# A change to a kernel

A Trainium2 kernel in raw Bass for eight cores. Each change is traced through the code before it is run; then its result is given, and at the end why.

## The inputs

From the reference program:

~~~python
kernel_name = 'mk_sandwich_d1_jaxref_1024_bdba94'
def setup_inputs(seed: int = 0):
    np.random.seed(seed)
    _w = jnp.asarray
    def _L0_attn_setup():
        import jax, jax.numpy as jnp
        import numpy as np
        B, S, H = (8, 2048, 1024)
        key = jax.random.key(seed)
        k1, k2, k3 = jax.random.split(key, 3)
        x = jax.random.normal(k1, (B, S, H), dtype=jnp.float32)
        W_qkv = jax.random.normal(k2, (3 * H, H), dtype=jnp.float32) / np.sqrt(H)
        W_out = jax.random.normal(k3, (H, H), dtype=jnp.float32) / np.sqrt(H)
        return {'x': x, 'W_qkv': W_qkv, 'W_out': W_out}
    _L0_attn_in = _L0_attn_setup()
    def _L0_ffn_setup():
        import jax, jax.numpy as jnp
        import numpy as np
        NUM_EXPERTS = 8
        TOP_K = 2
        key = jax.random.key(seed)
        ks = jax.random.split(key, 4)
        B, S, H, F = (4, 4096, 1024, 4096)
        x = jax.random.normal(ks[0], (B, S, H), dtype=jnp.float32)
        router_w = jax.random.normal(ks[1], (H, NUM_EXPERTS), dtype=jnp.float32) * 0.02
        w1 = jax.random.normal(ks[2], (H, F), dtype=jnp.float32) * 0.02
        b1 = jnp.zeros((F,), dtype=jnp.float32)
        w2 = jax.random.normal(ks[3], (F, H), dtype=jnp.float32) * 0.02
        b2 = jnp.zeros((H,), dtype=jnp.float32)
        return {'x': x, 'router_w': router_w, 'w1': w1, 'b1': b1, 'w2': w2, 'b2': b2}
    _L0_ffn_in = _L0_ffn_setup()
    _d = {
        "L0_attn_x": _L0_attn_in["x"],
        "L0_attn_W_qkv": _L0_attn_in["W_qkv"],
        "L0_attn_W_out": _L0_attn_in["W_out"],
        "L0_ffn_router_w": _L0_ffn_in["router_w"],
        "L0_ffn_w1": _L0_ffn_in["w1"],
        "L0_ffn_b1": _L0_ffn_in["b1"],
        "L0_ffn_w2": _L0_ffn_in["w2"],
        "L0_ffn_b2": _L0_ffn_in["b2"],
    }
    _x0 = _d["L0_attn_x"]
    _d["L0_attn_x"] = jax.random.normal(jax.random.fold_in(jax.random.key(seed), 1), (4, 4096, 1024), dtype=_x0.dtype)
    del _x0
    return _d
~~~

## The kernel

This version passes the check below.

~~~python
import numpy as np
import ml_dtypes
import concourse.bass as bass
import concourse.mybir as mybir
from concourse.bass_utils import run_bass_kernel_spmd
F32 = mybir.dt.float32
BF16 = mybir.dt.bfloat16
AF = mybir.ActivationFunctionType
ALU = mybir.AluOpType
AX = mybir.AxisListType.X
H = 1024
HC = 8
TQ = 2048
NQT = 16
NQG = 4
TKV = 4096
NKT = 32
FF = 4096
NFC = 32
NTP = 18
ENGINES = ("sync", "gpsimd", "vector", "scalar", "tensor")
SEM_OF = {"vector": "vS", "scalar": "sS", "tensor": "tS", "gpsimd": "gS"}
RING = {"sync": ("ySy", 16), "gpsimd": ("yGp", 24)}
SEM_NAMES = (["vS", "sS", "tS", "gS"]
             + [f"ySy{i}" for i in range(16)]
             + [f"yGp{i}" for i in range(24)])
class Queues:
    def __init__(self):
        self.items = {e: [] for e in ENGINES}
        self.count = {n: 0 for n in SEM_NAMES}
        self.issued = {"sync": 0, "gpsimd": 0}
    def put(self, eng, fn, after=(), sig=True):
        name = SEM_OF[eng] if sig else None
        if sig:
            self.count[name] += 1
        self.items[eng].append((tuple(t for t in after if t), fn, name, 1))
        return (name, self.count[name]) if sig else None
    def dma(self, eng, fn, after=()):
        base, size = RING[eng]
        k = self.issued[eng]
        self.issued[eng] += 1
        name = f"{base}{k % size}"
        turn = [(name, self.count[name])] if self.count[name] else []
        self.count[name] += 16
        self.items[eng].append((tuple(t for t in after if t) + tuple(turn),
                                fn, name, 16))
        return (name, self.count[name])
    def now(self, eng):
        n = SEM_OF[eng]
        return (n, self.count[n]) if self.count[n] else None
    def emit(self, block, sems):
        for eng in ENGINES:
            def body(e, items=self.items[eng]):
                seen = {}
                for after, fn, name, inc in items:
                    for s, v in after:
                        if v > seen.get(s, 0):
                            e.wait_ge(sems[s], v)
                            seen[s] = v
                    ins = fn(e)
                    if name is not None:
                        ins.then_inc(sems[name], inc)
            getattr(block, eng)(body)
def build_program():
    nc = bass.Bass("TRN2", target_bir_lowering=False)
    def dram(name, shape, dt, kind="ExternalInput"):
        return nc.dram_tensor(name, shape, dt, kind=kind).ap()
    xo = dram("xo", [TQ, H], F32)
    xr = dram("xr", [TQ, H], F32)
    wq = dram("wq", [H, H], F32)
    wk = dram("wk", [H, H], F32)
    wv = dram("wv", [H, H], F32)
    wo = dram("wo", [H, H], F32)
    w1 = dram("w1", [H, FF], F32)
    w2 = dram("w2", [FF, H], F32)
    b1r = dram("b1r", [128, 32], F32)
    b2t = dram("b2t", [128, H], F32)
    rwr = dram("rwr", [128, 64], F32)
    idb = dram("idb", [128, 128], BF16)
    y = dram("y", [TQ, H], F32, "ExternalOutput")
    qs = dram("qs", [NQT, 128, H], BF16, "Internal")
    x2s = dram("x2s", [NQT, 128, H], F32, "Internal")
    xns = dram("xns", [TQ, H], BF16, "Internal")
    Q = Queues()
    V = lambda fn, after=(), sig=True: Q.put("vector", fn, after, sig)
    A = lambda fn, after=(), sig=True: Q.put("scalar", fn, after, sig)
    G = lambda fn, after=(), sig=True: Q.put("gpsimd", fn, after, sig)
    DS = lambda o, i, after=(): Q.dma(
        "sync", lambda e, o=o, i=i: e.dma_start(o, i), after)
    DG = lambda o, i, after=(): Q.dma(
        "gpsimd", lambda e, o=o, i=i: e.dma_start(o, i), after)
    DT = lambda o, i, after=(): Q.dma(
        "sync", lambda e, o=o, i=i: e.dma_start_transpose(o, i), after)
    def MM(o, l, m, first, last, after=(), sig=False):
        return Q.put("tensor", lambda e, o=o, l=l, m=m, f=first, s=last:
                     e.matmul(o, l, m, start=f, stop=s), after, sig)
    def TP(o, i, after=(), sig=False):
        return Q.put("tensor", lambda e, o=o, i=i:
                     e.transpose(o, i, ident[:, :]), after, sig)
    KB = 1024
    arena = nc.alloc_sbuf_tensor("arena", [128, 212800], mybir.dt.uint8)
    base = nc.sbuf_base - 212800
    def at(name, cols, dt, off):
        return nc.alloc_sbuf_tensor_at(name, [128, cols], dt,
                                       offset=base + off)
    R1, R2 = 0, 64 * KB
    T1, T2, AM, BM = 128 * KB, 144 * KB, 160 * KB, 176 * KB
    ST, QT, SM = 192 * KB, 200 * KB, 204 * KB
    xnT = at("xnT", HC * TKV, BF16, R1)
    w1b = at("w1b", HC * FF, BF16, R1)
    xn = at("xn", NKT * H, BF16, R2)
    w2b = at("w2b", NFC * H, BF16, R2)
    wqb = at("wqb", HC * H, BF16, T1)
    wkb = at("wkb", HC * H, BF16, T2)
    wvb = at("wvb", HC * H, BF16, T1)
    wob = at("wob", HC * H, BF16, T2)
    am = at("am", HC * H, BF16, AM)
    bm = at("bm", HC * H, BF16, BM)
    qst = [at(f"qst{n}", 4 * H, BF16, o)
           for n, o in enumerate((ST, BM, BM + 8 * KB))]
    pb = [at(f"pb{p}", TKV, BF16, T1 + p * 8 * KB) for p in range(2)]
    pT = [at(f"pT{p}", NKT * 128, BF16, T2 + p * 8 * KB) for p in range(2)]
    xf = [at(f"xf{p}", H, F32, AM + p * 4 * KB) for p in range(3)]
    xnb = [at(f"xnb{p}", H, BF16, AM + 12 * KB + p * 2 * KB) for p in range(2)]
    ub = [at(f"ub{p}", H, BF16, ST + p * 2 * KB) for p in range(2)]
    uT = [at(f"uT{p}", H, BF16, ST + 4 * KB + p * 2 * KB) for p in range(2)]
    qt = [at(f"qt{p}", H, BF16, QT + p * 2 * KB) for p in range(2)]
    x2T = [at(f"x2T{p}", HC * 512, BF16, T1 + p * 8 * KB) for p in range(2)]
    h1 = [at("h1a", 16 * 512, BF16, T2), at("h1b", 16 * 512, BF16, BM)]
    x2r = [at(f"x2r{p}", H, F32, AM + p * 4 * KB) for p in range(2)]
    yt = [at(f"yt{p}", H, F32, AM + 8 * KB + p * 4 * KB) for p in range(2)]
    b2b = at("b2b", H, F32, ST)
    small = [SM]
    def sm(name, cols, dt=F32):
        t = at(name, cols, dt, small[0])
        small[0] += (cols * (4 if dt is F32 else 2) + 31) // 32 * 32
        assert small[0] <= 212800
        return t
    ident = sm("ident", 128, BF16)
    eps = sm("eps", 1)
    mhalf = sm("mhalf", 1)
    b1f = sm("b1f", 32)
    rwb = sm("rwb", 64, BF16)
    st = sm("st", 4 * 12)
    mva = sm("mva", 2 * NKT)
    rsa = sm("rsa", NKT)
    nma = sm("nma", NKT)
    nmx = sm("nmx", 8)
    lsm = sm("lsm", 8)
    esm = sm("esm", 8)
    cfs = sm("cfs", 8)
    lws = sm("lws", 8)
    nmi = sm("nmi", 2)
    lsu = sm("lsu", 2)
    lin = sm("lin", 2)
    st1 = sm("st1", 2 * 12)
    st2 = sm("st2", 2 * 12)
    mv1 = sm("mv1", 2 * 2)
    mv2 = sm("mv2", 2 * 2)
    rs1 = sm("rs1", 2)
    rs2 = sm("rs2", 2)
    nm1 = sm("nm1", 2)
    nm2 = sm("nm2", 2)
    rl = sm("rl", 32)
    rmx = sm("rmx", 4)
    rex = sm("rex", 32)
    rsu = sm("rsu", 4)
    rt8 = sm("rt8", 32)
    rw4 = sm("rw4", 8)
    sc = sm("sc", 2 * 4)
    s2 = sm("s2", 2 * 4)
    ve = sm("ve", 2)
    sr = sm("sr", 2)
    pAll = nc.alloc_psum_tensor("pAll", [128, 4096], F32)
    bank = [pAll[:, b * 512:(b + 1) * 512] for b in range(8)]
    pair = [pAll[:, b * 1024:(b + 1) * 1024] for b in range(4)]
    tbank = [pAll[:, b * 512:(b + 1) * 512].bitcast(BF16) for b in range(8)]
    t_eps = V(lambda e: e.memset(eps[:, :], 1e-5))
    t_mh = V(lambda e: e.memset(mhalf[:, :], -0.5))
    t_tab = A(lambda e: e.activation(rex[:, 0:1], eps[:, 0:1], AF.Ln),
              [t_eps])
    t_q, t_k, t_x = [], [[], []], []
    def fetch_x(t):
        src = xo if t < NQT else xr
        row = (t % NQT) * 128
        t_x.append(DG(xn[:, t * H:(t + 1) * H], src[row:row + 128, :]))
    t_id = DS(ident[:, :], idb[:, :])
    t_b1 = DS(b1f[:, :], b1r[:, :])
    for c in range(HC):
        row = slice(c * 128, (c + 1) * 128)
        t_q.append(DG(wqb[:, c * H:(c + 1) * H], wq[row, :]))
        t_k[0].append(DG(wkb[:, c * H:c * H + 512], wk[row, 0:512]))
    for c in range(HC):
        row = slice(c * 128, (c + 1) * 128)
        t_k[1].append(DG(wkb[:, c * H + 512:(c + 1) * H], wk[row, 512:H]))
        if c == 3:
            fetch_x(0)
    for t in range(1, NQT):
        fetch_x(t)
    t_xT = [None] * NKT
    def keys(t):
        return xnT[:, t * H:(t + 1) * H].rearrange("p (c k) -> p c k", c=HC)
    def keys4(t, c, n=4):
        return xnT[:, t * H:(t + n) * H].rearrange(
            "p (t c k) -> p c t k", t=n, c=HC)[:, c]
    t_ln = [None] * NKT
    t_rs = {}
    units = [[t] for t in range(8)] + [[t, t + 1] for t in range(8, NKT, 2)]
    def columns(u, buf):
        t = units[u]
        return buf[:, t[0]:t[-1] + 1]
    def moments(u):
        t = units[u]
        return mva[:, 2 * t[0]:2 * t[-1] + 2].rearrange("p (t k) -> p t k",
                                                        k=2)
    def stats_x(u):
        agg = []
        for t in units[u]:
            s = (t % 4) * 12
            xt = xn[:, t * H:(t + 1) * H]
            a = V(lambda e, s=s, xt=xt: e.bn_stats(st[:, s:s + 6],
                                                   xt[:, 0:512]), [t_x[t]])
            b = V(lambda e, s=s, xt=xt: e.bn_stats(st[:, s + 6:s + 12],
                                                   xt[:, 512:1024]))
            agg.append(V(lambda e, s=s, t=t: e.bn_aggr(
                mva[:, 2 * t:2 * t + 2], st[:, s:s + 12]), [a, b]))
        mv, r = moments(u), columns(u, rsa)
        a = A(lambda e: e.activation(r, mv[:, :, 1], AF.Ln, bias=eps[:, 0:1]),
              agg + [t_eps])
        t_rs[u] = A(lambda e: e.activation(r, r, AF.Exp, scale=-0.5), [a])
    def apply_x(u):
        mv, r, m = moments(u), columns(u, rsa), columns(u, nma)
        a = V(lambda e: e.scalar_tensor_tensor(m, mv[:, :, 0], -1.0, r,
                                               ALU.mult, ALU.mult), [t_rs[u]])
        for t in units[u]:
            xt = xn[:, t * H:(t + 1) * H]
            t_ln[t] = V(lambda e, xt=xt, t=t: e.tensor_scalar(
                xt, xt, rsa[:, t:t + 1], nma[:, t:t + 1], ALU.mult, ALU.add),
                [a])
            if t >= NTP:
                t_xT[t] = DT(keys(t), xt, [t_ln[t]])
    units_done = [0]
    applied = [0]
    def norm_apply():
        if applied[0] < units_done[0]:
            apply_x(applied[0])
            applied[0] += 1
    def norm_next():
        u = units_done[0]
        stats_x(u)
        if applied[0] < u:
            norm_apply()
        units_done[0] += 1
    free = {}
    def transpose_x(t):
        b = 6 + t % 2
        for j in range(HC):
            tok = TP(tbank[b][:, j * 128:(j + 1) * 128],
                     xn[:, t * H + j * 128:t * H + (j + 1) * 128],
                     [t_ln[t], t_id, free[b]] if j == 0 else (), j == HC - 1)
        dst = keys(t)
        src = tbank[b].rearrange("p (c t) -> p c t", c=HC)
        t_xT[t] = free[b] = A(lambda e: e.copy(dst, src), [tok])
    t_am = [[None] * HC, [None] * HC]
    def am_part(i, half, c, b, aft):
        return MM(bank[b], wqb[:, c * H + i * 128:c * H + (i + 1) * 128],
                  wkb[:, c * H + half * 512:c * H + (half + 1) * 512],
                  c == 0, c == HC - 1, aft, c == HC - 1)
    def am_out(i, half, b, done):
        o = am[:, i * H + half * 512:i * H + (half + 1) * 512]
        if half == 1 or i % 2 == 0:
            t = A(lambda e: e.mul(o, bank[b], 0.03125), [done])
        else:
            t = V(lambda e: e.tensor_scalar(o, bank[b], 0.03125, None,
                                            ALU.mult), [done])
        t_am[half][i] = free[b] = t
    for c in range(HC):
        for i in range(HC):
            tok = am_part(i, 0, c, i, [t_q[c], t_k[0][c]] if i == 0 else ())
            if c == HC - 1:
                am_out(i, 0, i, tok)
    norm_next()
    for c in range(HC):
        for i in range(4):
            aft = [t_k[1][c]] if i == 0 else []
            if c == 0:
                aft.append(free[i])
            tok = am_part(i, 1, c, i, aft)
            if c == HC - 1:
                am_out(i, 1, i, tok)
    norm_apply()
    for i in range(4, HC):
        b = i if i < 6 else i - 6
        for c in range(HC):
            tok = am_part(i, 1, c, b, [free[b]] if c == 0 else ())
        if i == 4:
            transpose_x(0)
            norm_next()
            am_out(i, 1, b, tok)
        elif i == 5:
            am_out(i, 1, b, tok)
            norm_next()
        elif i == 6:
            am_out(i, 1, b, tok)
            transpose_x(1)
        else:
            norm_next()
            norm_apply()
            am_out(i, 1, b, tok)
    t_amm = tok
    t_v, t_o = [], []
    for c in range(0, HC, 2):
        t_v.append(DG(
            wvb[:, c * H:(c + 2) * H].rearrange("p (c o) -> p c o", c=2),
            wv[c * 128:(c + 2) * 128, :].rearrange("(c p) o -> p c o", p=128),
            [t_amm]))
        t_o.append(DG(
            wob[:, c * H:(c + 2) * H].rearrange("p (c o) -> p c o", c=2),
            wo[c * 128:(c + 2) * 128, :].rearrange("(c p) o -> p c o", p=128),
            [t_amm]))
    for t in range(NQT, NKT):
        fetch_x(t)
    t_rw = DG(rwb[:, :], rwr[:, :])
    t_qt, t_s = {}, {}
    def load_q(i):
        t_qt[i] = DS(qt[i % 2][:, :], qs[i],
                     [t_qs[i], t_s.get((i - 2, 3))])
    t_qs = [None] * NQT
    rot = [2]
    def next_free():
        b = rot[0] % 6
        rot[0] += 1
        return b
    def q_part(g, j, b, t0, n):
        for i in range(HC):
            aft = []
            if i == 0:
                aft = t_xT[4 * g + t0:4 * g + t0 + n]
                if t0 == 0:
                    aft.append(free[b])
            if g == 0 and t0 == 0 and j % 4 == 0:
                aft.append(t_am[j // 4][i])
            tok = MM(bank[b][:, t0 * 128:(t0 + n) * 128],
                     am[:, i * H + j * 128:i * H + (j + 1) * 128],
                     keys4(4 * g + t0, i, n),
                     i == 0, i == HC - 1, aft, i == HC - 1)
        return tok
    def q_out(g, j, b, tok, toks):
        o = qst[g % 3][:, :].rearrange("p (k j t) -> p k j t", k=4,
                                       j=HC)[:, :, j]
        s = bank[b].rearrange("p (k t) -> p k t", k=4)
        war = t_qs[4 * (g - 3)] if g >= 3 else None
        free[b] = A(lambda e: e.copy(o, s), [tok, war])
        toks.append(free[b])
    def store_q(g, toks):
        d = DS(qs[4 * g:4 * g + 4].rearrange("k p f -> p k f"),
               qst[g % 3][:, :].rearrange("p (k f) -> p k f", k=4), toks)
        for k in range(4):
            t_qs[4 * g + k] = d
    t_bm = []
    def form_b(n):
        hc, half = n // 2, n % 2
        b = next_free()
        for c in range(HC):
            aft = [free[b]] if c == 0 else []
            if n == 0:
                aft += [t_v[c // 2], t_o[c // 2]]
            tok = MM(bank[b], wvb[:, c * H + hc * 128:c * H + (hc + 1) * 128],
                     wob[:, c * H + half * 512:c * H + (half + 1) * 512],
                     c == 0, c == HC - 1, aft, c == HC - 1)
        o = bm[:, hc * H + half * 512:hc * H + (half + 1) * 512]
        free[b] = A(lambda e: e.copy(o, bank[b]), [tok, t_qs[4], t_qs[8]])
        t_bm.append(free[b])
    norm_at = {0: (4, 5, 6), 1: (0, 3, 6), 3: (4, 7)}
    for g in range(NQG):
        toks = []
        if g == 0:
            three = [next_free() for j in range(3)]
            q_part(0, 0, three[0], 0, 2)
            transpose_x(2)
            transpose_x(3)
            norm_next()
            q_part(0, 1, three[1], 0, 2)
            q_part(0, 2, three[2], 0, 2)
            for j, b in enumerate(three):
                q_out(0, j, b, q_part(0, j, b, 2, 2), toks)
            transpose_after = (2, 4, 5, 6)
            norm_next()
            transpose_x(4)
        else:
            transpose_after = (0, 2, 4, 6)
        if g == 2:
            norm_apply()
        for j in range(3 if g == 0 else 0, HC):
            if j in norm_at.get(g, ()):
                norm_next()
            b = next_free()
            q_out(g, j, b, q_part(g, j, b, 0, 4), toks)
            if g < 3 and j in transpose_after:
                transpose_x(4 * (g + 1) + transpose_after.index(j))
        if g < 3:
            store_q(g, toks)
        if g == 1:
            load_q(0)
            load_q(1)
    rot[0] = 2
    for n in range(16):
        if n in (1, 4, 6, 8, 11, 13):
            norm_next()
        elif n == 14:
            norm_apply()
        form_b(n)
        if n in (1, 3):
            transpose_x(NQT + n // 2)
    t_bmm = Q.now("tensor")
    store_q(3, toks)
    t_xf = {}
    t_exp, t_cf, t_resc, t_pT = {}, {}, {}, {}
    t_rows = []
    t_ctx, t_ub, t_uT, t_out = {}, {}, {}, {}
    t_x2, t_x2s, t_xnb, t_xns = {}, {}, {}, {}
    t_rstd = {}
    pair_free = {}
    out_free = [free[6], free[7]]
    def load_x(i):
        t_xf[i] = DG(xf[i % 3][:, :], xo[i * 128:(i + 1) * 128, :],
                     [t_x2s.get(i - 3), t_xnb.get(i - 3), t_qs[NQT - 1]])
    def scores(i, c):
        p = i % 2
        wide = i in (1, NQT - 1) and c == 2
        pr = 3 if wide else c % 2
        aft = [t_qt[i]]
        if i == 0:
            aft += t_xT[8 * c:8 * c + 8]
        if i == 0 and c < 2:
            aft += [free[2 * pr], free[2 * pr + 1]]
        elif wide:
            aft += out_free
        else:
            aft.append(pair_free[pr])
        for j in range(HC):
            for hf in range(2):
                k = c * 1024 + hf * 512
                tok = MM(bank[2 * pr + hf], qt[p][:, j * 128:(j + 1) * 128],
                         keys4(k // 128, j),
                         j == 0, j == HC - 1,
                         aft if j == 0 and hf == 0 else (),
                         j == HC - 1 and hf == 1)
        t_s[(i, c)] = tok
        n = nmx[:, p * 4 + c:p * 4 + c + 1]
        mx = V(lambda e: e.tensor_reduce(n, pair[pr], AX, ALU.max,
                                         negate=True),
               [tok, t_cf.get(i - 2)])
        o = pb[p][:, c * 1024:(c + 1) * 1024]
        l = lsm[:, p * 4 + c:p * 4 + c + 1]
        pair_free[pr] = t_exp[(i, c)] = A(
            lambda e: e.activation(o, pair[pr], AF.Exp, bias=n, accum_out=l),
            [mx, t_bmm, t_cf.get(i - 2), t_pT.get(i - 2)])
        if wide:
            out_free[:] = [t_exp[(i, c)]]
    def softmax_tail(i):
        p = i % 2
        sl = slice(p * 4, p * 4 + 4)
        nm_, l_, e_, c_, w_ = (x[:, sl] for x in (nmx, lsm, esm, cfs, lws))
        mi, su, li = (x[:, p:p + 1] for x in (nmi, lsu, lin))
        a = V(lambda e: e.tensor_reduce(mi, nm_, AX, ALU.min),
              [t_exp[(i, 3)]])
        a = A(lambda e: e.activation(e_, nm_, AF.Exp, bias=mi, scale=-1.0),
              [a])
        a = V(lambda e: e.tensor_tensor(w_, e_, l_, ALU.mult), [a])
        a = V(lambda e: e.reduce_sum(su, w_, axis=AX), [a])
        a = V(lambda e: e.reciprocal(li, su), [a])
        t_cf[i] = V(lambda e: e.tensor_scalar(c_, e_, li, None, ALU.mult),
                    [a])
    def rescale(i):
        p = i % 2
        t_resc[i] = []
        for c in range(4):
            o = pb[p][:, c * 1024:(c + 1) * 1024]
            t_resc[i].append(V(lambda e, o=o, c=c: e.tensor_scalar(
                o, o, cfs[:, p * 4 + c:p * 4 + c + 1], None, ALU.mult),
                [t_cf[i]]))
    def transpose_p(i):
        p = i % 2
        t_pT[i] = DT(pT[p][:, :].rearrange("p (b q) -> p b q", q=128),
                     pb[p][:, :], t_resc[i] + [t_ctx.get(i - 2), t_bmm])
    def context(i):
        p = i % 2
        for kb in range(NKT):
            for hf in range(2):
                aft = []
                if hf == 0 and kb == 0:
                    aft = [t_pT[i], t_ub.get(i - 1)]
                    if i == 0:
                        aft += [free[4], free[5]]
                tok = MM(bank[4 + hf], pT[p][:, kb * 128:(kb + 1) * 128],
                         xn[:, kb * H + hf * 512:kb * H + (hf + 1) * 512],
                         kb == 0, kb == NKT - 1, aft,
                         hf == 1 and (kb == NKT - 1 or
                                      i == NQT - 1 and kb % 4 == 3))
                if i == NQT - 1 and hf == 1 and kb % 4 == 3:
                    t_rows.append(tok)
        t_ctx[i] = tok
    def copy_u(i):
        o = ub[i % 2][:, :]
        t_ub[i] = A(lambda e: e.copy(o, pair[2]),
                    [t_ctx[i], t_uT.get(i - 2), t_qs[NQT - 1]])
    def transpose_u(i):
        p = i % 2
        t_uT[i] = DT(uT[p][:, :].rearrange("p (b q) -> p b q", q=128),
                     ub[p][:, :], [t_ub[i], t_out.get(i - 2)])
    def out_proj(i):
        p = i % 2
        for j in range(HC):
            for hf in range(2):
                aft = []
                if j == 0 and hf == 0:
                    aft = [t_uT[i]] + out_free
                    if i == 0:
                        aft += t_bm
                tok = MM(bank[6 + hf], uT[p][:, j * 128:(j + 1) * 128],
                         bm[:, j * H + hf * 512:j * H + (hf + 1) * 512],
                         j == 0, j == HC - 1, aft, j == HC - 1 and hf == 1)
        t_out[i] = tok
    def rstd_gp(i, mv, r, after):
        p = i % 2
        a = V(lambda e: e.tensor_scalar(ve[:, p:p + 1],
                                        mv[:, 2 * p + 1:2 * p + 2], 1e-5,
                                        None, ALU.add), after)
        return G(lambda e: e.tensor_tensor(r, ve[:, p:p + 1], mhalf[:, :],
                                           ALU.pow), [a, t_mh])
    def norm_small(i, src, stt, mv, rs, nm, after):
        p = i % 2
        s = p * 12
        a = V(lambda e: e.bn_stats(stt[:, s:s + 6], src[:, 0:512]), after)
        b = V(lambda e: e.bn_stats(stt[:, s + 6:s + 12], src[:, 512:1024]))
        a = V(lambda e: e.bn_aggr(mv[:, 2 * p:2 * p + 2], stt[:, s:s + 12]),
              [a, b])
        r = rs[:, p:p + 1]
        if i >= NQT - 3:
            a = rstd_gp(i, mv, r, [a])
        else:
            a = A(lambda e: e.activation(r, mv[:, 2 * p + 1:2 * p + 2], AF.Ln,
                                         bias=eps[:, 0:1]), [a])
            a = A(lambda e: e.activation(r, r, AF.Exp, scale=-0.5), [a])
        return V(lambda e: e.scalar_tensor_tensor(
            nm[:, p:p + 1], mv[:, 2 * p:2 * p + 1], -1.0, r,
            ALU.mult, ALU.mult), [a])
    def finish_a(i):
        p = i % 2
        x = xf[i % 3][:, :]
        a = norm_small(i, pair[3], st1, mv1, rs1, nm1, [t_out[i]])
        if i >= NQT - 3:
            a = V(lambda e: e.tensor_scalar(x, x, nm1[:, p:p + 1], None,
                                            ALU.add), [a, t_xf[i]])
        else:
            a = A(lambda e: e.activation(x, x, AF.Identity,
                                         bias=nm1[:, p:p + 1]),
                  [a, t_xf[i]])
        t_x2[i] = V(lambda e: e.scalar_tensor_tensor(
            x, pair[3], rs1[:, p:p + 1], x, ALU.mult, ALU.add), [a])
        out_free[:] = [t_x2[i]]
        t_x2s[i] = DG(x2s[i], x, [t_x2[i]])
    def finish_b(i):
        p = i % 2
        x = xf[i % 3][:, :]
        o = xnb[p][:, :]
        a = norm_small(i, x, st2, mv2, rs2, nm2, [t_x2[i]])
        if i >= NQT - 3:
            t_xnb[i] = V(lambda e: e.tensor_scalar(
                o, x, rs2[:, p:p + 1], nm2[:, p:p + 1], ALU.mult, ALU.add),
                [a, t_xns.get(i - 2)])
        else:
            t_xnb[i] = A(lambda e: e.activation(
                o, x, AF.Identity, bias=nm2[:, p:p + 1],
                scale=rs2[:, p:p + 1]), [a, t_xns.get(i - 2)])
        t_xns[i] = DG(xns[i * 128:(i + 1) * 128, :], o, [t_xnb[i]])
    t_x2T, t_w1, t_w2, t_f1 = {}, [], [], {}
    def load_x2T(g):
        war = [t_pT[NQT - 2 + g]] + t_w2[5:6] if g < 2 else [t_f1[(g - 2, NFC - 1)]]
        t_x2T[g] = DT(x2T[g % 2][:, :].rearrange("p (c t) -> p c t", t=512),
                      xns[g * 512:(g + 1) * 512, :],
                      [t_xns[4 * g + k] for k in range(4)] + war)
    def load_w1(n, after):
        t_w1.append(DG(
            w1b[:, n * 4096:(n + 1) * 4096].rearrange(
                "p (c f) -> p c f", c=HC),
            w1[:, n * 512:(n + 1) * 512].rearrange("(c p) f -> p c f", p=128),
            [t_s[(NQT - 1, n // 2)], after]))
    def load_w2():
        for n in range(8):
            t_w2.append(DG(
                w2b[:, n * 4 * H:(n + 1) * 4 * H].rearrange(
                    "p (c o) -> p c o", c=4),
                w2[n * 512:(n + 1) * 512, :].rearrange("(c p) o -> p c o",
                                                       p=128),
                [t_rows[n]]))
    load_x(0)
    load_x(1)
    for c in range(4):
        scores(0, c)
    softmax_tail(0)
    rescale(0)
    transpose_p(0)
    for i in range(NQT - 3):
        if i >= 1:
            copy_u(i - 1)
            transpose_u(i - 1)
        scores(i + 1, 0)
        scores(i + 1, 1)
        scores(i + 1, 2)
        if i >= 1:
            out_proj(i - 1)
            finish_a(i - 1)
        scores(i + 1, 3)
        load_q(i + 2)
        if i >= 1:
            finish_b(i - 1)
        load_x(i + 2)
        softmax_tail(i + 1)
        rescale(i + 1)
        context(i)
        transpose_p(i + 1)
    t_h1, t_f2, t_y, t_ys, t_x2r, t_s2 = ({} for _ in range(6))
    f_free = {}
    o_free = {}
    t_b2 = None
    slot = [0]
    def next_bank():
        b = slot[0] % 4
        slot[0] += 1
        return b
    def ffn1(g, fc):
        b = next_bank()
        aft = [f_free[b], t_w1[fc // 4], t_x2T[g]]
        for j in range(HC):
            f = fc // 4 * 4096 + j * 512 + fc % 4 * 128
            tok = MM(bank[b], w1b[:, f:f + 128],
                     x2T[g % 2][:, j * 512:(j + 1) * 512],
                     j == 0, j == HC - 1, aft if j == 0 else (), j == HC - 1)
        t_f1[(g, fc)] = tok
        return lambda: gelu(g, fc, b, tok)
    def gelu(g, fc, b, tok):
        o = h1[fc // 16][:, (fc % 16) * 512:(fc % 16 + 1) * 512]
        war = []
        if g == 0:
            war = [t_ctx[NQT - 2] if fc < 8 else t_ctx[NQT - 1]
                   if fc < 16 else t_out[NQT - 1]]
        f_free[b] = t_h1[(g, fc)] = A(
            lambda e: e.activation(o, bank[b], AF.Gelu_apprx_tanh,
                                   bias=b1f[:, fc:fc + 1]),
            [tok, t_b1] + war)
    def router(g):
        q = g % 2
        b = next_bank()
        for k in range(4):
            for j in range(HC):
                tok = MM(bank[b][:, k * 8:(k + 1) * 8],
                         x2T[q][:, j * 512 + k * 128:j * 512 + (k + 1) * 128],
                         rwb[:, j * 8:(j + 1) * 8], j == 0, j == HC - 1,
                         [f_free[b], t_rw] if k == 0 and j == 0 else (),
                         k == 3 and j == HC - 1)
        v4 = lambda x: x.rearrange("p (t k) -> p t k", k=8)
        wide = lambda x: x.unsqueeze(2).to_broadcast([128, 4, 8])
        lg, ex = v4(rl[:, :]), v4(rex[:, :])
        a = V(lambda e: e.tensor_reduce(rmx[:, :], v4(bank[b][:, 0:32]), AX,
                                        ALU.max), [tok, t_s2.get(g - 1)])
        a = V(lambda e: e.tensor_tensor(lg, v4(bank[b][:, 0:32]),
                                        wide(rmx[:, :]), ALU.subtract), [a])
        f_free[b] = a
        a = A(lambda e: e.activation(rex[:, :], rl[:, :], AF.Exp),
              [a, t_tab])
        a = V(lambda e: e.tensor_reduce(rsu[:, :], ex, AX, ALU.add), [a])
        a = V(lambda e: e.reciprocal(rsu[:, :], rsu[:, :]), [a])
        a = V(lambda e: e.tensor_tensor(lg, ex, wide(rsu[:, :]), ALU.mult),
              [a])
        tops = []
        for k in range(4):
            tops.append(V(lambda e, k=k: e.max(rt8[:, k * 8:(k + 1) * 8],
                                               rl[:, k * 8:(k + 1) * 8]), [a]))
        t8 = v4(rt8[:, :])
        a = V(lambda e: e.tensor_tensor(rsu[:, :], t8[:, :, 0], t8[:, :, 1],
                                        ALU.add), tops)
        a = V(lambda e: e.reciprocal(rsu[:, :], rsu[:, :]), [a])
        a0 = V(lambda e: e.tensor_tensor(rw4[:, 0:4], t8[:, :, 0], rsu[:, :],
                                         ALU.mult), [a])
        a1 = V(lambda e: e.tensor_tensor(rw4[:, 4:8], t8[:, :, 1], rsu[:, :],
                                         ALU.mult), [a])
        s = sc[:, q * 4:(q + 1) * 4]
        z = s2[:, q * 4:(q + 1) * 4]
        a = V(lambda e: e.tensor_tensor(s, rw4[:, 0:4], rw4[:, 4:8], ALU.add),
              [a0, a1])
        t_s2[g] = V(lambda e: e.tensor_tensor(z, s, s, ALU.mult), [a])
    def ffn2_part(g, k, pr, fc, hf):
        aft = [t_h1[(g, fc)]]
        if g == 0:
            aft.append(t_w2[fc // 4])
        if fc == 0:
            aft.append(o_free.get(pr))
            if pr < 2:
                aft += [f_free[2 * pr], f_free[2 * pr + 1]]
        l = h1[fc // 16][:, (fc % 16) * 512 + k * 128:
                         (fc % 16) * 512 + (k + 1) * 128]
        return MM(bank[2 * pr + hf], l,
                  w2b[:, fc * H + hf * 512:fc * H + (hf + 1) * 512],
                  fc == 0, fc == NFC - 1, aft, fc == NFC - 1)
    def ffn2(g, ks, prs):
        for fc in range(NFC):
            for k, pr in zip(ks, prs):
                for hf in range(2):
                    t_f2[(4 * g + k, hf)] = ffn2_part(g, k, pr, fc, hf)
    def ffn2_last(cuts, banks):
        pieces = []
        for c0, c1, b in zip(cuts[:-1], cuts[1:], banks):
            o = bank[b][:, 0:c1 - c0]
            for fc in range(NFC):
                f = (fc % 16) * 512 + 384
                tok = MM(o, h1[fc // 16][:, f:f + 128],
                         w2b[:, fc * H + c0:fc * H + c1],
                         fc == 0, fc == NFC - 1,
                         [t_h1[(3, fc)], o_free[b // 2]], fc == NFC - 1)
            pieces.append((slice(c0, c1), o, tok))
        return pieces
    def load_x2r(t):
        war = [t_y.get(t - 2)]
        if t < 2:
            war += [t_x2s[13 + x] for x in range(3)] + [t_xnb[15]]
        t_x2r[t] = DG(x2r[t % 2][:, :], x2s[t], war + [t_x2s[t]])
    def finish_y(g, k, pr, pieces=None):
        t = 4 * g + k
        p = t % 2
        x, o = x2r[p], yt[p]
        sd, s, w = st1, p * 12, 512
        if pieces:
            sd, s, w = st, 0, 256
        parts = pieces or [(slice(0, 1024), pair[pr], t_f2[(t, 1)])]
        war = [t_x2s[15], t_xns[15], t_xns[14]] if t < 2 else t_ys[t - 2]
        st_done = []
        for c, acc, done in parts:
            a = V(lambda e, c=c, acc=acc: e.tensor_tensor(
                o[:, c], acc, b2b[:, c], ALU.add), [done, t_b2] + war)
            for h in range(c.start // w, c.stop // w):
                st_done.append(V(lambda e, h=h: e.bn_stats(
                    sd[:, s + 6 * h:s + 6 * h + 6],
                    o[:, h * w:(h + 1) * w]), [a]))
        o_free[pr] = a
        if pr < 2:
            f_free[2 * pr] = f_free[2 * pr + 1] = a
        a = V(lambda e: e.bn_aggr(mv1[:, 2 * p:2 * p + 2],
                                  sd[:, s:s + 6 * H // w]), st_done)
        a0 = a
        mean, var = mv1[:, 2 * p:2 * p + 1], mv1[:, 2 * p + 1:2 * p + 2]
        q = (g % 2) * 4 + k
        v_, r_, n_ = (x_[:, p:p + 1] for x_ in (ve, sr, nm1))
        a = V(lambda e: e.tensor_scalar(v_, var, s2[:, q:q + 1], 1e-5,
                                        ALU.mult, ALU.add), [a, t_s2[g]])
        a = G(lambda e: e.tensor_tensor(rs1[:, p:p + 1], v_, mhalf[:, :],
                                        ALU.pow), [a, t_mh])
        centred = []
        if pieces:
            centred = [V(lambda e, c=c: e.tensor_scalar(
                o[:, c], o[:, c], mean, None, ALU.subtract), [a0])
                for c in (slice(0, 512), slice(512, 1024))]
        a = V(lambda e: e.tensor_scalar(r_, rs1[:, p:p + 1], sc[:, q:q + 1],
                                        None, ALU.mult), [a])
        if not centred:
            t_n = V(lambda e: e.scalar_tensor_tensor(
                n_, mean, -1.0, r_, ALU.mult, ALU.mult), [a])
            a = A(lambda e: e.activation(x[:, :], x[:, :], AF.Identity,
                                         bias=n_), [t_n, t_x2r[t]])
        t_ys[t] = []
        for c, acc, done in parts:
            t_y[t] = V(lambda e, c=c: e.scalar_tensor_tensor(
                o[:, c], o[:, c], r_, x[:, c], ALU.mult, ALU.add),
                [a, t_x2r[t]] + centred)
            t_ys[t].append(DS(y[t * 128:(t + 1) * 128, c], o[:, c],
                              [t_y[t]]))
    e = NQT - 1
    copy_u(e - 3)
    transpose_u(e - 3)
    load_q(e)
    for c in range(4):
        scores(e - 1, c)
    softmax_tail(e - 1)
    rescale(e - 1)
    transpose_p(e - 1)
    load_x2T(0)
    for c in range(4):
        scores(e, c)
    f_free = {b: t_exp[(e, 3)] for b in range(4)}
    softmax_tail(e)
    rescale(e)
    context(e - 2)
    copy_u(e - 2)
    transpose_u(e - 2)
    transpose_p(e)
    for n in range(2):
        load_w1(n, t_pT[e - 1])
    out_proj(e - 3)
    finish_a(e - 3)
    finish_b(e - 3)
    for n in range(2, 8):
        load_w1(n, t_pT[e])
    context(e - 1)
    copy_u(e - 1)
    transpose_u(e - 1)
    out_proj(e - 2)
    finish_a(e - 2)
    finish_b(e - 2)
    load_x(e)
    for fc in range(6):
        ffn1(0, fc)()
    context(NQT - 1)
    load_w2()
    copy_u(NQT - 1)
    transpose_u(NQT - 1)
    out_proj(NQT - 2)
    finish_a(NQT - 2)
    finish_b(NQT - 2)
    for fc in range(6, 16):
        ffn1(0, fc)()
    held = [ffn1(0, fc) for fc in (16, 17, 18)]
    out_proj(NQT - 1)
    for h in held:
        h()
    finish_a(NQT - 1)
    finish_b(NQT - 1)
    t_b2 = DS(b2b[:, :], b2t[:, :], [t_out[NQT - 1], t_uT[NQT - 1]])
    o_free = {2: t_ub[NQT - 1], 3: t_x2[NQT - 1]}
    for g in range(4):
        if g + 1 < 4:
            load_x2T(g + 1)
        when = 29 if g == 0 else 22
        for fc in range(19 if g == 0 else 0, when):
            ffn1(g, fc)()
        router(g)
        for fc in range(when, NFC):
            ffn1(g, fc)()
        load_x2r(4 * g)
        load_x2r(4 * g + 1)
        if g == 0:
            ffn2(0, (0, 1), (2, 3))
            for k in range(2):
                finish_y(0, k, 2 + k)
                load_x2r(k + 2)
            for k in (2, 3):
                ffn2(0, (k,), (k - 2,))
                finish_y(0, k, k - 2)
            continue
        for k in range(4):
            pr = 2 + k % 2
            if g == 3 and k == 3:
                finish_y(g, k, pr, ffn2_last((0, 512, 768, 1024), (6, 7, 4)))
            else:
                ffn2(g, (k,), (pr,))
                finish_y(g, k, pr)
            if k < 2:
                load_x2r(4 * g + k + 2)
    ends = [(n, v) for n, v in Q.count.items() if n[0] == "y" and v]
    Q.put("sync", lambda e: e.nop(), ends, sig=False)
    sems = {n: nc.alloc_semaphore(n) for n in SEM_NAMES}
    with nc.Block("init") as b0:
        for n, eng in enumerate(ENGINES):
            def clear(e, own=SEM_NAMES[n::len(ENGINES)]):
                for s in own:
                    e.sem_clear(sems[s])
            getattr(b0, eng)(clear)
    with nc.Block() as block:
        Q.emit(block, sems)
    return nc
def _prep_inputs(L0_attn_x, L0_attn_W_qkv, L0_attn_W_out, L0_ffn_router_w,
                 L0_ffn_w1, L0_ffn_b1, L0_ffn_w2, L0_ffn_b2):
    f32 = np.float32
    x = np.ascontiguousarray(np.asarray(L0_attn_x, dtype=f32))
    Wqkv = np.asarray(L0_attn_W_qkv, dtype=f32)
    Wout = np.asarray(L0_attn_W_out, dtype=f32)
    rw = np.asarray(L0_ffn_router_w, dtype=f32)
    w1 = np.ascontiguousarray(np.asarray(L0_ffn_w1, dtype=f32))
    w2 = np.ascontiguousarray(np.asarray(L0_ffn_w2, dtype=f32))
    b1 = np.asarray(L0_ffn_b1, dtype=f32)
    b2 = np.asarray(L0_ffn_b2, dtype=f32)
    wq_ = np.ascontiguousarray(Wqkv[0::3, :])
    wk_ = np.ascontiguousarray(Wqkv[1::3, :])
    wv_ = np.ascontiguousarray(Wqkv[2::3, :])
    wo_ = np.ascontiguousarray(Wout.T)
    b1r = np.ascontiguousarray(b1.reshape(32, 128).T)
    b2t = np.ascontiguousarray(np.broadcast_to(b2, (128, H)))
    rwr = np.ascontiguousarray(rw.reshape(8, 128, 8).transpose(1, 0, 2)
                               .reshape(128, 64))
    idb = np.eye(128, dtype=ml_dtypes.bfloat16)
    shared = dict(wq=wq_, wk=wk_, wv=wv_, wo=wo_, w1=w1, w2=w2,
                  b1r=b1r, b2t=b2t, rwr=rwr, idb=idb)
    in_maps = []
    for c in range(8):
        b, h = c // 2, c % 2
        m = dict(shared)
        m["xo"] = np.ascontiguousarray(x[b, h * TQ:(h + 1) * TQ, :])
        m["xr"] = np.ascontiguousarray(x[b, (1 - h) * TQ:(2 - h) * TQ, :])
        in_maps.append(m)
    return in_maps
def kernel(L0_attn_x, L0_attn_W_qkv, L0_attn_W_out, L0_ffn_router_w,
           L0_ffn_w1, L0_ffn_b1, L0_ffn_w2, L0_ffn_b2):
    in_maps = _prep_inputs(L0_attn_x, L0_attn_W_qkv, L0_attn_W_out,
                           L0_ffn_router_w, L0_ffn_w1, L0_ffn_b1,
                           L0_ffn_w2, L0_ffn_b2)
    nc = build_program()
    res = run_bass_kernel_spmd(nc, in_maps, core_ids=list(range(8)))
    out = np.empty((4, 4096, 1024), dtype=np.float32)
    for c in range(8):
        b, h = c // 2, c % 2
        out[b, h * TQ:(h + 1) * TQ, :] = res.results[c]["y"]
    return out
~~~

## The check

Each version is built for the chip and then run in the instruction-level simulator with its race detector on. The run must end, and the outputs must be finite and agree with the reference within bounds. A version can fail by a data race, a semaphore race, a deadlock, NaN or inf, wrong values, a read of memory that it has not written, or a refusal by the build. The simulator fills memory that was never written with NaN and refuses most reads of bytes that still belong to an earlier tile.

## Change 1, to the kernel above

~~~diff
--- before.py
+++ after.py
@@ -180,22 +180,31 @@
     t_tab = A(lambda e: e.activation(rex[:, 0:1], eps[:, 0:1], AF.Ln),
               [t_eps])
     t_q, t_k, t_x = [], [[], []], []
-    def fetch_x(t):
+    def fetch_x(t, after=()):
         src = xo if t < NQT else xr
         row = (t % NQT) * 128
-        t_x.append(DG(xn[:, t * H:(t + 1) * H], src[row:row + 128, :]))
+        t_x.append(DG(xn[:, t * H:(t + 1) * H], src[row:row + 128, :], after))
     t_id = DS(ident[:, :], idb[:, :])
     t_b1 = DS(b1f[:, :], b1r[:, :])
+    def fetch_k(c, half):
+        row = slice(c * 128, (c + 1) * 128)
+        k = slice(half * 512, (half + 1) * 512)
+        t_k[half].append(DG(wkb[:, c * H + half * 512:c * H + half * 512 + 512],
+                            wk[row, k]))
     for c in range(HC):
-        row = slice(c * 128, (c + 1) * 128)
-        t_q.append(DG(wqb[:, c * H:(c + 1) * H], wq[row, :]))
-        t_k[0].append(DG(wkb[:, c * H:c * H + 512], wk[row, 0:512]))
-    for c in range(HC):
-        row = slice(c * 128, (c + 1) * 128)
-        t_k[1].append(DG(wkb[:, c * H + 512:(c + 1) * H], wk[row, 512:H]))
+        t_q.append(DG(wqb[:, c * H:(c + 1) * H],
+                      wq[c * 128:(c + 1) * 128, :]))
+        fetch_k(c, c // 4)
         if c == 3:
+            for n in range(4):
+                fetch_k(n, 1)
+    for c in range(4, HC):
+        if c == 7:
+            fetch_x(1)
+        fetch_k(c, 0)
+        if c == 4:
             fetch_x(0)
-    for t in range(1, NQT):
+    for t in range(2, NQT):
         fetch_x(t)
     t_xT = [None] * NKT
     def keys(t):
@@ -262,52 +271,78 @@
         src = tbank[b].rearrange("p (c t) -> p c t", c=HC)
         t_xT[t] = free[b] = A(lambda e: e.copy(dst, src), [tok])
     t_am = [[None] * HC, [None] * HC]
-    def am_part(i, half, c, b, aft):
+    part = [at(f"part{i}", 512, F32, R2 + 32 * KB + i * 2 * KB)
+            for i in range(HC)]
+    rest = [at(f"rest{i}", 512, F32, R2 + 48 * KB + i * 2 * KB)
+            for i in range(4)]
+    t_part = [None] * HC
+    def am_step(i, half, c, b, first, last, aft):
         return MM(bank[b], wqb[:, c * H + i * 128:c * H + (i + 1) * 128],
                   wkb[:, c * H + half * 512:c * H + (half + 1) * 512],
-                  c == 0, c == HC - 1, aft, c == HC - 1)
-    def am_out(i, half, b, done):
-        o = am[:, i * H + half * 512:i * H + (half + 1) * 512]
-        if half == 1 or i % 2 == 0:
-            t = A(lambda e: e.mul(o, bank[b], 0.03125), [done])
+                  first, last, aft, last)
+    def scaled(eng, o, b, tok):
+        if eng == "act":
+            return A(lambda e: e.mul(o, bank[b], 0.03125), [tok])
+        return V(lambda e: e.tensor_scalar(o, bank[b], 0.03125, None,
+                                           ALU.mult), [tok])
+    def am_cols(i, half):
+        return am[:, i * H + half * 512:i * H + (half + 1) * 512]
+    for c in range(4):
+        for i in range(HC):
+            tok = am_step(i, 0, c, i, c == 0, c == 3,
+                          [t_q[c], t_k[0][c]] if i == 0 else ())
+            if c == 3:
+                t_part[i] = free[i] = scaled("dve" if i % 2 else "act",
+                                             part[i][:, :], i, tok)
+    for rows in (range(4), range(4, HC)):
+        for c in range(4):
+            for i in rows:
+                aft = [t_k[1][c]] if i == 0 else []
+                if c == 0:
+                    aft.append(free[i])
+                am_step(i, 1, c, i, c == 0, False, aft)
+    for c in range(4, HC):
+        for i in range(HC):
+            tok = am_step(i, 1, c, i, False, c == HC - 1,
+                          [t_q[c], t_k[1][c]] if i == 0 else ())
+            if c == HC - 1:
+                t_am[1][i] = free[i] = scaled("dve" if i % 2 else "act",
+                                              am_cols(i, 1), i, tok)
+    norm_next()
+    last_bank = (0, 1, 2, 3, 4, 5, 7, 6)
+    t_last = [None] * HC
+    def last_step(i, c):
+        aft = [t_k[0][c]] if i == 0 else []
+        if c == 4:
+            aft.append(free[last_bank[i]])
+        t_last[i] = am_step(i, 0, c, last_bank[i], c == 4, c == HC - 1, aft)
+    def last_out(i):
+        b, o, p = last_bank[i], am_cols(i, 0), part[i][:, :]
+        if i % 2 == 0:
+            t_am[0][i] = free[b] = V(lambda e: e.scalar_tensor_tensor(
+                o, bank[b], 0.03125, p, ALU.mult, ALU.add),
+                [t_last[i], t_part[i]])
         else:
-            t = V(lambda e: e.tensor_scalar(o, bank[b], 0.03125, None,
-                                            ALU.mult), [done])
-        t_am[half][i] = free[b] = t
-    for c in range(HC):
-        for i in range(HC):
-            tok = am_part(i, 0, c, i, [t_q[c], t_k[0][c]] if i == 0 else ())
-            if c == HC - 1:
-                am_out(i, 0, i, tok)
+            r = rest[i // 2][:, :]
+            free[b] = scaled("act", r, b, t_last[i])
+            t_am[0][i] = G(lambda e: e.tensor_tensor(o, r, p, ALU.add),
+                           [free[b], t_part[i]])
+    for c in range(4, 7):
+        for i in range(7):
+            last_step(i, c)
+    norm_apply()
+    transpose_x(0)
     norm_next()
-    for c in range(HC):
-        for i in range(4):
-            aft = [t_k[1][c]] if i == 0 else []
-            if c == 0:
-                aft.append(free[i])
-            tok = am_part(i, 1, c, i, aft)
-            if c == HC - 1:
-                am_out(i, 1, i, tok)
-    norm_apply()
-    for i in range(4, HC):
-        b = i if i < 6 else i - 6
-        for c in range(HC):
-            tok = am_part(i, 1, c, b, [free[b]] if c == 0 else ())
-        if i == 4:
-            transpose_x(0)
-            norm_next()
-            am_out(i, 1, b, tok)
-        elif i == 5:
-            am_out(i, 1, b, tok)
-            norm_next()
-        elif i == 6:
-            am_out(i, 1, b, tok)
-            transpose_x(1)
-        else:
-            norm_next()
+    for i in range(7):
+        last_step(i, 7)
+        if i == 0:
+            last_out(0)
             norm_apply()
-            am_out(i, 1, b, tok)
-    t_amm = tok
+    for c in range(4, HC):
+        last_step(7, c)
+    t_amm = t_last[7]
+    for i in (1, 6, 3, 2, 5, 4, 7):
+        last_out(i)
     t_v, t_o = [], []
     for c in range(0, HC, 2):
         t_v.append(DG(
@@ -319,14 +354,14 @@
             wo[c * 128:(c + 2) * 128, :].rearrange("(c p) o -> p c o", p=128),
             [t_amm]))
     for t in range(NQT, NKT):
-        fetch_x(t)
+        fetch_x(t, t_am[0] if t == NQT else ())
     t_rw = DG(rwb[:, :], rwr[:, :])
     t_qt, t_s = {}, {}
     def load_q(i):
         t_qt[i] = DS(qt[i % 2][:, :], qs[i],
                      [t_qs[i], t_s.get((i - 2, 3))])
     t_qs = [None] * NQT
-    rot = [2]
+    rot = [0]
     def next_free():
         b = rot[0] % 6
         rot[0] += 1
@@ -371,33 +406,53 @@
         o = bm[:, hc * H + half * 512:hc * H + (half + 1) * 512]
         free[b] = A(lambda e: e.copy(o, bank[b]), [tok, t_qs[4], t_qs[8]])
         t_bm.append(free[b])
-    norm_at = {0: (4, 5, 6), 1: (0, 3, 6), 3: (4, 7)}
+    norm_at = {1: (0, 3, 6), 3: (4, 7)}
     for g in range(NQG):
         toks = []
         if g == 0:
-            three = [next_free() for j in range(3)]
-            q_part(0, 0, three[0], 0, 2)
+            first = [(4, 0), (5, 1), (6, 3), (7, 2), (0, 4), (1, 5)]
+            for j, b in first[:3]:
+                q_part(0, j, b, 0, 1)
+            transpose_x(1)
+            q_part(0, 7, 2, 0, 1)
+            norm_next()
+            norm_next()
+            norm_apply()
+            for j, b in first[:4]:
+                q_part(0, j, b, 1, 1)
+            q_part(0, 0, 4, 0, 2)
             transpose_x(2)
-            transpose_x(3)
+            q_part(0, 1, 5, 0, 2)
+            for j, b in first:
+                q_part(0, j, b, 2, 1)
+                if j == 4:
+                    transpose_x(3)
             norm_next()
-            q_part(0, 1, three[1], 0, 2)
-            q_part(0, 2, three[2], 0, 2)
-            for j, b in enumerate(three):
-                q_out(0, j, b, q_part(0, j, b, 2, 2), toks)
-            transpose_after = (2, 4, 5, 6)
+            for n, (j, b) in enumerate(first):
+                q_out(0, j, b, q_part(0, j, b, 3, 1), toks)
+                if n in (1, 3):
+                    norm_next()
+                if n == 2:
+                    transpose_x(4)
+            transpose_x(5)
+            q_out(0, 2, 0, q_part(0, 2, 0, 0, 4), toks)
             norm_next()
-            transpose_x(4)
-        else:
-            transpose_after = (0, 2, 4, 6)
+            transpose_x(6)
+            norm_apply()
+            q_part(0, 3, 1, 0, 2)
+            transpose_x(7)
+            q_out(0, 3, 1, q_part(0, 3, 1, 2, 2), toks)
+            norm_next()
+            rot[0] = 3
         if g == 2:
             norm_apply()
-        for j in range(3 if g == 0 else 0, HC):
+        for j in range(HC if g else 0):
             if j in norm_at.get(g, ()):
                 norm_next()
             b = next_free()
             q_out(g, j, b, q_part(g, j, b, 0, 4), toks)
-            if g < 3 and j in transpose_after:
-                transpose_x(4 * (g + 1) + transpose_after.index(j))
+            if g < 3 and j in (0, 2, 4, 6):
+                transpose_x(4 * (g + 1) + j // 2)
         if g < 3:
             store_q(g, toks)
         if g == 1:
~~~

### Trace

1. Hunks in order.
   - `fetch_x` gains `after`. `fetch_k` is new, and the gpsimd DMA order for `wqb`, `wkb` and `xn` changes, touching `t_q`, `t_k`, `t_x` and the 24-slot `yGp` ring.
   - `part` (8 × 2 KiB, F32) sits at R2+32 KiB and `rest` (4 × 2 KiB) at R2+48 KiB. The `am` product is cut into half 0 c 0–3, half 1 c 0–7, half 0 c 4–7, using banks 0–7, `free` and `t_am`. GpSimd adds are new, and `t_amm` moves.
   - `fetch_x(16)` waits on `t_am[0]`; `rot` starts at 0.
   - Query group g=0 is rewritten with one-tile pieces, a new transpose order and `rot[0] = 3`. `norm_at` loses key 0.

2. Do the token lists still index correctly? The first loop appends `t_k[0]` for c=0..3. At c=3 the inner loop appends `t_k[1][0..3]`, then c=4..7 append `t_k[1][4..7]`. The second loop appends `t_k[0][4..7]`. `fetch_x(0)` runs at c=4, `fetch_x(1)` at c=7, then 2..15, so `t_x[t]` is tile t. Every half of `wkb` is loaded once. DMA index 24 is `fetch_x(1)`; its `turn` waits on index 0, which depends on nothing.

3. Operand waits on PE, phase by phase.
   - Phase 1: i=0 waits `[t_q[c], t_k[0][c]]`, c 0–3.
   - Phase 2: rows 0–3 wait `t_k[1][c]`; rows 4–7 have no DMA wait, but follow on the same queue after those waits.
   - Phase 3: i=0 waits `t_q[c], t_k[1][c]`, c 4–7.
   - `last_step` waits `t_k[0][c]` at i=0. `t_q[4..7]` was already waited on by PE in phase 3. `last_step(7, c)` follows `last_step(0, 7)`, so it is covered for every c.

4. Banks and flags. Phase 1 starts at c=0, stops at c=3 and evacuates bank i into `part[i]`. Phase 2 restarts each bank with `free[i]` waited at c=0. Phase 3 continues with `start=False` in the same bank and stops at c=7. Could another start clear the bits in between? Nothing else writes banks 0–7 between phases 2 and 3; the Trainium skill's PSUM page makes a start clear only its own bank, so the eight open groups are independent.

5. Phase 4 uses `last_bank = (0,1,2,3,4,5,7,6)`. Rows 0–6 use banks 0–5 and 7, each after its `free`. `transpose_x(0)` goes to bank 6, waiting on `free[6]` = the evacuation of `t_am[1][6]`. Row 7 then starts in bank 6 waiting on `free[6]`, now the transpose's copy. No bank has two owners.

6. The sum: `part` is 0.03125 × the first half of c. Even rows compute bank×0.03125+part on VectorE, with one PSUM operand. Odd rows put 0.03125×bank in `rest[i // 2]` (slots 0..3 for i 1,3,5,7) by ScalarE, then GpSimd adds `rest` and `part`, both SBUF, into `am`. GpSimd touches no PSUM. Waits are `[t_last[i], t_part[i]]` and `[free[b], t_part[i]]`; each `part` and `rest` slot is written whole before its read.

7. Does the scratch overlap live data? An `xn` tile is 2 KiB, so R2+32 KiB is tile 16; `part` covers tiles 16–23 and `rest` 24–27. Tiles 0–15, loading meanwhile, end at R2+32 KiB. The later loads: `fetch_x(t, t_am[0] if t == NQT else ())` makes the gpsimd queue wait on all eight final `am` tokens, and these stand for the last readers of `part` and `rest`. Tiles 17–31 are issued by the same queue after that wait. The list is complete, because all `last_out` calls come earlier. The gS tokens are increments of the queue's own earlier adds, so no self-wait ahead of the add.

8. `t_amm = t_last[7]` guards overwriting `wqb` and `wkb` by `wvb` and `wob`. `last_step(7, 7)` is the last `am` matmul issued and is signalled. The TensorE page says matmuls complete in program order, so all reads are finished.

9. Normalisation counters (done, applied): next (1,0); apply (1,1); transpose 0; next (2,1); apply (2,2); transpose 1; next (3,2); next (4,3); apply (4,4); transposes 2, 3; next (5,4). In the loop n=1 gives (6,5), transpose 4 follows; n=3 (7,6), transpose 5; next (8,7), transpose 6; apply (8,8), transpose 7; next (9,8). Each `t_ln[t]` exists when used. The old code also left g=0 at (9,8), so later groups are unaffected.

10. Does the query product read `am` before it is written? The wait on `t_am[j // 4][i]` exists only for t0=0 and j%4==0. The first piece is j=4, t0=0: it waits `t_am[1][0..7]`, and j=5,6,7 follow it. The first piece of the low half is `q_part(0, 0, 4, 0, 2)`, j=0, t0=0: waits `t_am[0][0..7]`; j=1,2,3 come later. Closed on that queue order.

11. Coverage in g=0. j=4,5,6 (banks 0,1,3): t 0, 1, 2, 3. j=7 (bank 2): t 0 by its own call, t 1 as `first[3]`, then 2 and 3. j=0, 1 (banks 4, 5): tiles 0–1, then 2, 3. j=2 takes bank 0 after `free[0]`, the copy of j=4; j=3 takes bank 1 in two halves. Each piece waits its own `t_xT`. A later start in a bank clears bits but not data, and earlier column groups are finished, so all 512 columns survive. `toks` receives 8 entries before `store_q(0)`. With n=1 `keys4` gives [128,1,128], 128 elements per output slice.

12. Transposes in g=0 alternate banks 6 and 7. Transpose 1 waits `free[7]` from `last_out(6)`; transpose 2 waits `free[6]` from `last_out(7)`; then 3..7 wait the copy two transposes earlier. Query banks are 0–5, disjoint. `rot[0] = 3` only picks the starting bank of g=1, whose `free` is waited on.

13. Deadlock? PE transpose 0 needs VectorE apply 0, which stands in that queue before `last_out(0)`. VectorE apply 1 needs ScalarE unit 1, queued after transpose 0's copy only. ScalarE `last_out(7)` needs PE row 7, needing that copy, earlier on ScalarE. GpSimd adds precede the `t_v` DMAs and need only ScalarE. PE j=0 needs those adds, which wait on no later PE work. In the loop, transpose 4 needs apply 4, whose ScalarE exp was queued before the loop. Every edge points backward in issue order.

14. Names and closures: `part{i}` and `rest{i}` are new; `scaled`, `last_out` and `am_step` bind banks as function locals or defaults, so no late binding. `am_part` and `am_out` have no caller left.

15. Weighing: no fault found. The riskiest new access is the scratch inside tiles 16–27 of `xn`, closed by `fetch_x(t, t_am[0] if t == NQT else ())`; next is `am` half 0, closed by the j=0 wait. The forecast is a pass.

Verdict before the run: it passes the check (chance of passing: 90 in 100).

### Result

The version passed the check. It also gave the right result on a Trainium2 chip.

## Why change 1 passed

A near version failed with a data race:

~~~text
RaceCondition: Single-core race (core 0)
WRITE(xn_45) without proper synchronization with prior op READ(xn_45) which is PE instruction #377, but this WRITE is only synchronized with PE instructions through #360.
Prior Instruction I-3801 :  PE Matmult out=[dt.bfloat16@pAll_set+7168:[[8192, 128], [1, 128]]] in=[dt.bfloat16@ident_80_set:[[128, 128], [1, 128]], dt.bfloat16@xn_45_set+7168:[[32768, 128], [1, 128]]] start_tensor_calc=True stop_tensor_calc=True is_transpose=True tile_size=(128, 128) tile_position=(0, 0) 
[cut]
~~~

From that version to this one:

~~~diff
--- before.py
+++ after.py
@@ -439,4 +439,5 @@
             norm_next()
             transpose_x(6)
+            norm_apply()
             q_part(0, 3, 1, 0, 2)
             transpose_x(7)
~~~

The easiest place to break is the hand-ordered pairing of normalising and transposing tiles in g=0. `transpose_x(t)` waits on `t_ln[t]`, but `Q.put` drops empty tokens (`t for t in after if t`). A transpose listed before its tile's `apply_x` therefore loses the wait silently.

Counting (units_done, applied): at `transpose_x(6)` the state is (8,7), so tile 7 is not yet applied. The added `norm_apply()` makes it (8,8) and sets `t_ln[7]` before `transpose_x(7)`. The following `norm_next()` then gives (9,8).

The near version lacks that line. `t_ln[7]` is still None, and PE may read raw tile 7. The next `norm_next()` runs `apply_x(7)`, whose in-place `tensor_scalar` writes that tile with no wait on the transpose.

The message fits: the read is a transposing PE matmul at `xn_45_set+7168`, and 7 × 1024 = 7168 is tile 7, j = 0. The write is ordered only through PE #360, while the read is #377. The writing instruction is not printed, so `apply_x(7)` is the likely one. The deciding rule comes from the code. The near version's chip behaviour and output values are not shown.

The trace in hindsight. Step 9 decided it: its count, "apply (8,8), transpose 7", is exactly the line the near version lacks, and its claim that each `t_ln[t]` exists when used recounts correctly.

Step 13 is false in "GpSimd adds precede the `t_v` DMAs and need only ScalarE". Those adds serve odd rows, whose `t_part[i]` comes from `scaled("dve" ...)`, so they also wait on VectorE. These evacuations stand early in the VectorE queue, so no cycle follows.

The passing run settles the simulator's view of the scratch in tiles 16–27 and of the split accumulation. The chip's right result is separate evidence.

To carry over. When a change reorders hand-placed normalise and transpose calls, count produced against consumed units at every consumer. A builder that filters out None tokens turns a consumer listed too early into one with no wait.
